# A change to a kernel

A Trainium2 kernel in Tile. Each change is traced through the code before it is run; then its result is given, and at the end why.

## The inputs

From the reference program:

~~~python
kernel_name = 'mk_recurrent_d4_jaxref_r8_f5cb34'
~~~

The reference program's inputs, by name, type and shape:

~~~text
L0_attn_X: float32 [2, 1024, 128]
L0_attn_Wq: float32 [2048, 128]
L0_attn_Wk: float32 [2048, 128]
L0_attn_Wv: float32 [2048, 128]
L0_attn_Wo: float32 [128, 2048]
L0_attn_lambda_q1: float32 [8, 128]
L0_attn_lambda_k1: float32 [8, 128]
L0_attn_lambda_q2: float32 [8, 128]
L0_attn_lambda_k2: float32 [8, 128]
L0_attn_rms_scale: float32 [256]
L0_ffn_w1_w: float32 [512, 128]
L0_ffn_w1_s: float32 [512]
L0_ffn_w2_w: float32 [512, 128]
L0_ffn_w2_s: float32 [512]
L0_ffn_h1_w: float32 [512, 512]
L0_ffn_h1_s: float32 [512]
L0_ffn_h2_w: float32 [512, 512]
L0_ffn_h2_s: float32 [512]
L0_ffn_w3_w: float32 [128, 512]
L0_ffn_w3_s: float32 [128]
L1_attn_W_qkv: float32 [384, 128]
L1_attn_W_o: float32 [128, 128]
L1_ffn_gate_w: float32 [8, 128]
L1_ffn_expert_w1: float32 [8, 128, 256]
L1_ffn_expert_w2: float32 [8, 256, 128]
L1_ffn_ln_gamma: float32 [128]
L1_ffn_ln_beta: float32 [128]
L2_attn_attn_circuit_params: float32 [16, 8]
L2_attn_ffn_circuit_params: float32 [16]
L2_attn_w1: float32 [512, 16]
L2_attn_b1: float32 [512]
L2_attn_w2: float32 [128, 512]
L2_attn_b2: float32 [128]
L2_attn_gamma1: float32 [128]
L2_attn_beta1: float32 [128]
L2_attn_gamma2: float32 [128]
L2_attn_beta2: float32 [128]
L2_ffn_gate_w: float32 [16, 128]
L2_ffn_Wg: float32 [16, 512, 128]
L2_ffn_Wu: float32 [16, 512, 128]
L2_ffn_Wd: float32 [16, 128, 512]
L2_ffn_Sg: float32 [256, 128]
L2_ffn_Su: float32 [256, 128]
L2_ffn_Sd: float32 [128, 256]
L3_attn_W1: float32 [128, 384]
L3_attn_b1: float32 [384]
L3_attn_W2: float32 [128, 128]
L3_attn_b2: float32 [128]
L3_ffn_kernel: float32 [128, 128]
L3_ffn_bias: float32 [128]
L3_ffn_a: float32 [128, 16]
L3_ffn_b: float32 [16, 128]
~~~

## The kernel

This version passes the check below. Parts that the changes do not touch are left out, as marked.

~~~python
import math
from contextlib import ExitStack
import numpy as np
import concourse.bass as bass
from concourse import mybir
from concourse.masks import make_identity
from concourse._compat import with_exitstack
F32 = mybir.dt.float32
BF16 = mybir.dt.bfloat16
I32 = mybir.dt.int32
AF = mybir.ActivationFunctionType
ALU = mybir.AluOpType
AX = mybir.AxisListType
PSUM = bass.MemoryType.PSUM
P = 128
B, S, D = 2, 1024, 128
NT = B * S // P
NG = NT // 4
EPS = 1e-5
H0, DH0, FF0 = 8, 128, 512
LAMBDA_INIT = 0.8 - 0.6 * math.exp(-0.3 * 1)
H1, DK, WIN = 16, 8, 64
E1, FF1 = 8, 256
KW = 192
NQ, FF2 = 16, 512
E2, I2, IS2 = 16, 512, 256
CAP = int(B * S * 2.0 / E2)
NEG_BIG = 1e10
QMAX = 7.0
RANK = 16
PV = {}
for _n, _w in (("rms", 2), ("w1_s", 4), ("w2_s", 4), ("h1_s", 4), ("h2_s", 4), ("b1", 4), ("bq", 4), ("bk", 4)):
    PV[_n] = (sum(w for _, w in PV.values()), _w)
BV = ("w3_s", "ln_g", "ln_b", "g1", "be1", "b2", "g2", "be2", "bv", "b2o")
WM = {}
for _n, _w in (
    ("qk1", 1024), ("v1", 128), ("o1", 128), ("gate1", E1),
    ("w2_2", 512), ("gate2", E2), ("sh", 768),
    ("qk3", 1024), ("v3", 128), ("o3", 128), ("kern", 128), ("lora_a", RANK),
):
    WM[_n] = (sum(w for _, w in WM.values()), _w)
NPV = sum(w for _, w in PV.values())
NWM = sum(w for _, w in WM.values())
class Ctx:
    pass
def copy_on(nc, which, out, in_):
    if which:
        nc.scalar.copy(out, in_)
    else:
        nc.vector.tensor_copy(out, in_)
def rsqrt(k, pool, out, in_, n):
    k.nc.gpsimd.tensor_tensor(out, in_, k.neg_half[:, :n], ALU.pow)
def normalise(k, pool, src, dst, gamma=None, beta=None, tag="ln"):
    nc = k.nc
    st = pool.tile([P, 4, 6], F32, tag=tag + "st", name="st")
    mv = pool.tile([P, 4, 2], F32, tag=tag + "mv", name="mv")
    ve = pool.tile([P, 4], F32, tag=tag + "ve", name="ve")
    rs = pool.tile([P, 4], F32, tag=tag + "rs", name="rs")
# ... lines 59 to 70 left out
def layernorm_in(k, li):
    nc, tc = k.nc, k.tc
    with (
        tc.tile_pool(name=f"ln{li}", bufs=3) as pool,
        tc.tile_pool(name=f"lnp{li}", bufs=4, space=PSUM) as pp,
    ):
        for g in range(NG):
            sl = slice(4 * g, 4 * g + 4)
            normalise(k, pool, k.x[:, sl, :], k.xn[:, sl, :])
            pt = pp.tile([P, 4, P], F32, tag="pt", name=f"pt{li}_{g}")
# ... lines 81 to 83 left out
def gate_residual(k, pool, t0, n, g, out=None):
    nc = k.nc
    sl = slice(t0, t0 + n)
    nc.gpsimd.tensor_tensor(g, g, k.s[:, sl, :], ALU.mult)
    nc.gpsimd.tensor_tensor(k.x[:, sl, :], k.x[:, sl, :], g, ALU.add)
    if out is not None:
        nc.sync.dma_start(out[:, sl, :], k.x[:, sl, :])
def l0_attention(k):
    nc, tc = k.nc, k.tc
    scaling = 1.0 / math.sqrt(DH0)
    with ExitStack() as ctx:
        wp = ctx.enter_context(tc.tile_pool(name="a0w", bufs=2))
        qkv = ctx.enter_context(tc.tile_pool(name="a0qkv", bufs=2))
        ep = ctx.enter_context(tc.tile_pool(name="a0e", bufs=2))
        tp = ctx.enter_context(tc.tile_pool(name="a0t", bufs=2))
        up = ctx.enter_context(tc.tile_pool(name="a0u", bufs=1))
        sp = ctx.enter_context(tc.tile_pool(name="a0s", bufs=4))
        p_sc = ctx.enter_context(tc.tile_pool(name="a0psc", bufs=2, space=PSUM))
        p_tr = ctx.enter_context(tc.tile_pool(name="a0ptr", bufs=2, space=PSUM))
        p_mm = ctx.enter_context(tc.tile_pool(name="a0pmm", bufs=2, space=PSUM))
        prod = sp.tile([P, 2, H0], F32, tag="prod", name="prod", bufs=1)
        nc.vector.tensor_tensor(prod, k.lam_in[:, 0::2, :], k.lam_in[:, 1::2, :], ALU.mult)
        pl = p_mm.tile([P, 512], F32, tag="mm", name="pl")
# ... lines 107 to 109 left out
        lam = sp.tile([P, 2, H0], F32, tag="lam", name="lam", bufs=1)
        nc.scalar.activation(lam.rearrange("p a h -> p (a h)"), pl[:, : 2 * H0], AF.Exp)
        neglam = sp.tile([P, H0], F32, tag="neglam", name="neglam", bufs=1)
        nc.vector.tensor_tensor(neglam, lam[:, 1, :], lam[:, 0, :], ALU.subtract)
        nc.vector.tensor_scalar(neglam, neglam, -LAMBDA_INIT, None, ALU.add)
        rms = sp.tile([P, 2], F32, tag="rms", name="rms", bufs=1)
        nc.vector.tensor_scalar(rms, k.pv("rms"), 1.0 - LAMBDA_INIT, None, ALU.mult)
        for h in range(H0):
            w = wp.tile([P, 3, 256], F32, tag="w", name=f"w0_{h}")
            nc.sync.dma_start(w, k.i["l0_qkv"][h].rearrange("p (a e) -> p a e", a=3))
            wo = wp.tile([P, 2, D], F32, tag="wo", name=f"wo0_{h}")
            nc.sync.dma_start(wo, k.i["l0_o"][h].rearrange("p (c d) -> p c d", c=2))
            for b in range(B):
                u = f"{h}_{b}"
                qT = qkv.tile([P, 2, S], F32, tag="qT", name=f"qT{u}")
                kT = qkv.tile([P, 2, S], F32, tag="kT", name=f"kT{u}")
                v = qkv.tile([P, 8, 256], F32, tag="v", name=f"v{u}")
                for m in range(2):
                    for n in range(2):
                        src = k.xnT[:, b * S + n * 512 : b * S + (n + 1) * 512]
                        pq = p_mm.tile([P, 512], F32, tag="mm", name=f"pq{u}_{m}{n}")
                        nc.tensor.matmul(pq, lhsT=w[:, 0, m * P : (m + 1) * P], rhs=src, start=True, stop=True)
                        nc.scalar.activation(qT[:, m, n * 512 : (n + 1) * 512], pq, AF.Copy, scale=scaling)
                        pk = p_mm.tile([P, 512], F32, tag="mm", name=f"pk{u}_{m}{n}")
                        nc.tensor.matmul(pk, lhsT=w[:, 1, m * P : (m + 1) * P], rhs=src, start=True, stop=True)
                        nc.vector.tensor_copy(kT[:, m, n * 512 : (n + 1) * 512], pk)
                for t in range(4):
                    pv = p_mm.tile([P, 2, 256], F32, tag="mm", name=f"pv{u}_{t}")
# ... lines 138 to 143 left out
                for hf in range(2):
                    uh = f"{u}_{hf}"
                    aT = tp.tile([P, 8, 512], F32, tag="aT", name=f"aT{uh}")
                    s1 = sp.tile([P, 4], F32, tag="s1", name=f"s1{uh}")
                    s2 = sp.tile([P, 4], F32, tag="s2", name=f"s2{uh}")
                    for qi in range(4):
                        q0 = hf * 512 + qi * P
                        e = []
                        for m in range(2):
                            ps = p_sc.tile([P, S], F32, tag="sc", name=f"sc{uh}_{qi}{m}")
# ... lines 154 to 161 left out
                            nm = sp.tile([P, 1], F32, tag=f"nm{m}", name=f"nm{uh}_{qi}{m}")
                            nc.vector.tensor_reduce(nm, ps, AX.X, ALU.max, negate=True)
                            em = ep.tile([P, S], F32, tag=f"e{m}", name=f"e{uh}_{qi}{m}")
# ... lines 165 to 167 left out
                        c = sp.tile([P, 1], F32, tag="c", name=f"c{uh}_{qi}")
# ... lines 169 to 173 left out
                        for a in range(2):
                            pt = p_tr.tile([P, 4, P], F32, tag="tr", name=f"tr{uh}_{qi}{a}")
# ... lines 176 to 179 left out
                    uT = up.tile([P, 2, 512], F32, tag="uT", name=f"uT{uh}")
                    sq = up.tile([P, 2, 512], F32, tag="sq", name=f"sq{uh}")
                    for d in range(2):
                        pu = p_mm.tile([P, 512], F32, tag="mm", name=f"pu{uh}_{d}")
# ... lines 184 to 189 left out
                    pm = p_mm.tile([P, 512], F32, tag="mm", name=f"pm{uh}")
                    po = p_mm.tile([P, 4, D], F32, tag="mm", name=f"po{uh}")
# ... lines 192 to 208 left out
                    fa = sp.tile([P, 4], F32, tag="fa", name=f"fa{uh}")
                    nc.vector.scalar_tensor_tensor(fa, s1, EPS, s1, ALU.mult, ALU.mult)
                    fv = sp.tile([P, 4], F32, tag="fv", name=f"fv{uh}")
                    nc.vector.scalar_tensor_tensor(fv, pm[:, 0:4], 1.0 / (2 * DH0), fa, ALU.mult, ALU.add)
                    f = sp.tile([P, 4], F32, tag="f", name=f"f{uh}")
# ... lines 214 to 222 left out
def l0_ffn(k, wf):
    nc, tc = k.nc, k.tc
    w12, hw, w3 = wf
    with (
        tc.tile_pool(name="f0", bufs=2) as pool,
        tc.tile_pool(name="f0t", bufs=3) as tmp,
        tc.tile_pool(name="f0p", bufs=8, space=PSUM) as pp,
    ):
        cur = pool.tile([P, 4, B * S], F32, tag="h", name="h0")
        for g in range(NG):
            cols = slice(g * 512, (g + 1) * 512)
            for j in range(4):
                pa = pp.tile([P, 512], F32, tag="mm", name=f"f0a{g}_{j}")
                nc.tensor.matmul(pa, lhsT=w12[:, 0, j * P : (j + 1) * P], rhs=k.xnT[:, cols], start=True, stop=True)
                pb = pp.tile([P, 512], F32, tag="mm", name=f"f0b{g}_{j}")
                nc.tensor.matmul(pb, lhsT=w12[:, 1, j * P : (j + 1) * P], rhs=k.xnT[:, cols], start=True, stop=True)
                a = tmp.tile([P, 512], F32, tag="a", name=f"f0s{g}_{j}")
                nc.scalar.activation(a, pa, AF.Silu, scale=k.pv("w1_s", j))
                nc.vector.scalar_tensor_tensor(cur[:, j, cols], pb, k.pv("w2_s", j), a, ALU.mult, ALU.mult)
        for l, sc in enumerate(("h1_s", "h2_s")):
            nxt = pool.tile([P, 4, B * S], F32, tag="h", name=f"h{l + 1}")
            for g in range(NG):
                cols = slice(g * 512, (g + 1) * 512)
                for j in range(4):
                    ph = pp.tile([P, 512], F32, tag="mm", name=f"f0h{l}_{g}_{j}")
# ... lines 248 to 253 left out
        for g in range(NG):
            po = pp.tile([P, 4, D], F32, tag="mm", name=f"f0o{g}")
# ... lines 256 to 261 left out
            y = tmp.tile([P, 4, D], F32, tag="y", name=f"f0y{g}")
# ... lines 263 to 265 left out
def l1_attention(k):
# ... lines 267 to 269 left out
    with ExitStack() as ctx:
        big = ctx.enter_context(tc.tile_pool(name="a1b", bufs=1))
        wk = ctx.enter_context(tc.tile_pool(name="a1w", bufs=2))
        ep = ctx.enter_context(tc.tile_pool(name="a1e", bufs=3))
        sp = ctx.enter_context(tc.tile_pool(name="a1s", bufs=4))
        p_sc = ctx.enter_context(tc.tile_pool(name="a1psc", bufs=2, space=PSUM))
        p_tr = ctx.enter_context(tc.tile_pool(name="a1ptr", bufs=2, space=PSUM))
        p_o = ctx.enter_context(tc.tile_pool(name="a1po", bufs=1, space=PSUM))
        p_m = ctx.enter_context(tc.tile_pool(name="a1pm", bufs=1, space=PSUM))
        masks = []
        for o in (0, half, 2 * half):
            m = big.tile([P, 2, KW], F32, tag=f"m{o}", name=f"mask{o}")
# ... lines 282 to 294 left out
        qT = big.tile([P, 4, B * S], F32, tag="qT", name="q1T")
        kT = big.tile([P, 4, B * S], F32, tag="kT", name="k1T")
        w = k.wm("qk1").rearrange("p (a g c) -> p a g c", a=2, g=4)
        for n in range(NG):
            cols = slice(n * 512, (n + 1) * 512)
            for g in range(4):
                pq = p_sc.tile([P, 2, 512], F32, tag="sc", name=f"q1p{n}_{g}")
# ... lines 302 to 305 left out
        for t in range(NT):
# ... lines 307 to 311 left out
            pv = p_m.tile([P, 2, D], F32, tag="m", name=f"v1p{t}")
            nc.tensor.matmul(pv[:, 0, :], lhsT=k.xnT[:, kc : kc + P], rhs=k.wm("v1"), start=True, stop=True)
            v = wk.tile([P, 3, D], F32, tag="v", name=f"v1_{t}")
# ... lines 315 to 322 left out
            po = p_o.tile([P, D], F32, tag="o", name=f"o1p{t}")
            ssum = sp.tile([P, H1], F32, tag="ss", name=f"ss{t}")
            for u in range(4):
                gg, ip = divmod(u, 2)
                ps = p_sc.tile([P, 4, 256], F32, tag="sc", name=f"sc1_{t}_{u}")
# ... lines 328 to 342 left out
                e = ep.tile([P, 2, 2, KW], F32, tag="e", name=f"e1_{t}_{u}")
# ... lines 344 to 351 left out
                nm = sp.tile([P, 4], F32, tag="nm", name=f"nm1_{t}_{u}")
# ... lines 353 to 363 left out
                pa = p_tr.tile([P, 4, P], F32, tag="tr", name=f"ta{t}_{u}")
# ... lines 365 to 367 left out
                pb = p_tr.tile([P, 2, P], F32, tag="tr", name=f"tb{t}_{u}")
                for ii in range(2):
                    nc.tensor.transpose(pb[:, ii, :], ep2[:, ii, P : 2 * P], k.ident)
                ea = ep.tile([P, 4, P], F32, tag="ea", name=f"ea{t}_{u}")
                nc.scalar.copy(ea, pa)
                eb = ep.tile([P, 2, P], F32, tag="eb", name=f"eb{t}_{u}")
# ... lines 374 to 380 left out
            rs = sp.tile([P, H1], F32, tag="rs", name=f"rs{t}")
            nc.vector.reciprocal(rs, ssum)
            o = wk.tile([P, H1, DK], F32, tag="o", name=f"o1_{t}")
# ... lines 384 to 387 left out
def attention_out(k, pool, pp, o, w, t, bias):
    nc = k.nc
    pt = pp.tile([P, P], F32, tag="m", name=f"aot{t}")
    nc.tensor.transpose(pt, o.rearrange("p h d -> p (h d)"), k.ident)
    oT = pool.tile([P, P], F32, tag="oT", name=f"aoT{t}")
    nc.scalar.copy(oT, pt)
    py = pp.tile([P, D], F32, tag="m", name=f"aoy{t}")
    nc.tensor.matmul(py, lhsT=oT, rhs=w, start=True, stop=True)
    if bias is None:
        nc.vector.tensor_copy(k.s[:, t, :], py)
    else:
        nc.vector.tensor_tensor(k.s[:, t, :], py, bias, ALU.add)
def softmax_parts(k, pool, pl, n):
    nc = k.nc
    mx = pool.tile([P, NT], F32, tag="gmx", name="gmx")
    nc.vector.tensor_reduce(mx, pl, AX.X, ALU.max)
    d = pool.tile([P, NT, n], F32, tag="gd", name="gd")
    nc.vector.tensor_tensor(d, pl, mx[:, :, None].to_broadcast([P, NT, n]), ALU.subtract)
    e = pool.tile([P, NT, n], F32, tag="ge", name="ge")
    nc.scalar.activation(e, d, AF.Exp)
    r = pool.tile([P, NT], F32, tag="gr", name="gr")
    nc.vector.tensor_reduce(r, e, AX.X, ALU.add)
    nc.vector.reciprocal(r, r)
    return d, e, r
def gate_logits(k, pp, w, n):
    nc = k.nc
    pl = pp.tile([P, NT, n], F32, tag="mm", name="gl")
    for t in range(NT):
        nc.tensor.matmul(pl[:, t, :], lhsT=k.xnT[:, t * P : (t + 1) * P], rhs=w, start=True, stop=True)
    return pl
def l1_ffn(k, w1, w2):
    nc, tc = k.nc, k.tc
    with (
        tc.tile_pool(name="f1g", bufs=1) as gp,
        tc.tile_pool(name="f1h", bufs=2) as hp,
        tc.tile_pool(name="f1t", bufs=3) as tmp,
        tc.tile_pool(name="f1p", bufs=8, space=PSUM) as pp,
    ):
        pl = gate_logits(k, pp, k.wm("gate1"), E1)
        d, e, r = softmax_parts(k, gp, pl, E1)
        rev = gp.tile([P, E1], F32, tag="rev", name="rev")
# ... lines 429 to 431 left out
        cand = gp.tile([P, NT, E1], F32, tag="cand", name="cand")
        nc.vector.tensor_scalar(cand, d, 0.0, None, ALU.is_ge)
        nc.vector.tensor_tensor(cand, cand, rev[:, None, :].to_broadcast([P, NT, E1]), ALU.mult)
        first = gp.tile([P, NT], F32, tag="first", name="first")
        nc.vector.tensor_reduce(first, cand, AX.X, ALU.max)
        wt = gp.tile([P, NT, E1], F32, tag="wt", name="wt")
        nc.vector.tensor_tensor(wt, cand, first[:, :, None].to_broadcast([P, NT, E1]), ALU.is_equal)
        tv = gp.tile([P, NT], F32, tag="tv", name="tv")
# ... lines 440 to 443 left out
        acc = gp.tile([P, NT, D], F32, tag="acc", name="acc1")
        for ex in range(E1):
            h = hp.tile([P, 2, B * S], F32, tag="h", name=f"h1_{ex}")
            for n in range(NG):
                cols = slice(n * 512, (n + 1) * 512)
                for c in range(2):
                    ph = pp.tile([P, 512], F32, tag="mm", name=f"f1h{ex}_{n}_{c}")
# ... lines 451 to 454 left out
            for n in range(NG):
                py = pp.tile([P, 4, D], F32, tag="mm", name=f"f1y{ex}_{n}")
# ... lines 457 to 468 left out
        for n in range(NG):
            y = tmp.tile([P, 4, D], F32, tag="y", name=f"f1z{n}")
# ... lines 471 to 473 left out
def accumulate(k, acc, py, w, first):
    if first:
        k.nc.vector.tensor_scalar(acc, py, w, None, ALU.mult)
    else:
        k.nc.vector.scalar_tensor_tensor(acc, py, w, acc, ALU.mult, ALU.add)
def cosine(k, pool, out, in_, n, tag):
    nc = k.nc
    big = 1.5 * 2.0**23
    hi = float(np.float32(6.28125))
    lo = 2.0 * math.pi - hi
    kk = pool.tile([P, n], F32, tag=tag, name="kk")
    nc.vector.tensor_scalar(kk, in_, 1.0 / (2.0 * math.pi), 0.25, ALU.mult, ALU.add)
    nc.vector.tensor_scalar(kk, kk, big, big, ALU.add, ALU.subtract)
    nc.vector.scalar_tensor_tensor(out, kk, -hi, in_, ALU.mult, ALU.add)
    nc.vector.scalar_tensor_tensor(out, kk, -lo, out, ALU.mult, ALU.add)
    nc.vector.tensor_scalar(out, out, -4.712388, 1.5707961, ALU.max, ALU.min)
    nc.scalar.activation(out, out, AF.Sin, bias=k.half_pi)
def l2_attention(k):
    nc, tc = k.nc, k.tc
    with (
        tc.tile_pool(name="a2", bufs=1) as pool,
        tc.tile_pool(name="a2t", bufs=2) as tmp,
        tc.tile_pool(name="a2p", bufs=3, space=PSUM) as pp,
        tc.tile_pool(name="a2q", bufs=2, space=PSUM) as pq,
    ):
        x1 = pool.tile([P, NT, D], F32, tag="x1", name="x1")
        q = pool.tile([P, NT, NQ], F32, tag="q", name="q2")
        qT = pool.tile([NQ, B * S], F32, tag="qT", name="q2T")
        h = pool.tile([P, 4, B * S], F32, tag="h", name="h2")
        for n in range(NG):
            sl = slice(4 * n, 4 * n + 4)
            c = tmp.tile([P, 4, D], F32, tag="c", name=f"c2_{n}")
# ... lines 506 to 513 left out
        qi = pool.tile([P, NT, NQ], F32, tag="qi", name="q2i")
# ... lines 515 to 520 left out
        for n in range(NG):
            pt = pq.tile([NQ, 4, P], F32, tag="t", name=f"q2t{n}")
# ... lines 523 to 525 left out
        for n in range(NG):
            cols = slice(n * 512, (n + 1) * 512)
            for j in range(4):
                ph = pp.tile([P, 512], F32, tag="mm", name=f"h2p{n}_{j}")
# ... lines 530 to 532 left out
        for n in range(NG):
            sl = slice(4 * n, 4 * n + 4)
            py = pp.tile([P, 4, D], F32, tag="mm", name=f"y2p{n}")
# ... lines 536 to 541 left out
            y = tmp.tile([P, 4, D], F32, tag="y", name=f"y2_{n}")
# ... lines 543 to 545 left out
def choose_tokens(k, pool, pp, p):
    nc = k.nc
    thr = pool.tile([P, E2], I32, tag="thr", name="thr")
    nc.vector.memset(thr, 0)
    def flat(a):
        return a.rearrange("p t e -> p (t e)")
    def count(mask, name):
        pc = pp.tile([P, NT, E2], F32, tag="sel", name=f"pc{name}")
        nc.tensor.matmul(flat(pc), lhsT=k.ones_h, rhs=flat(mask), start=True, stop=True)
        c = pool.tile([P, E2], F32, tag="cnt", name=f"cnt{name}", bufs=2)
        nc.vector.tensor_reduce(c, pc.rearrange("p t e -> p e t"), AX.X, ALU.add)
        return pc, c
    for bit in range(29, -1, -1):
        cand = pool.tile([P, E2], I32, tag="cnd", name=f"cnd{bit}", bufs=2)
        nc.vector.tensor_scalar(cand, thr, 1 << bit, None, ALU.bitwise_or)
        mask = pool.tile([P, NT, E2], BF16, tag="msk", name=f"msk{bit}", bufs=2)
# ... lines 562 to 564 left out
        _, c = count(mask, str(bit))
        inc = pool.tile([P, E2], I32, tag="inc", name=f"inc{bit}", bufs=2)
# ... lines 567 to 569 left out
    gt = pool.tile([P, NT, E2], BF16, tag="gt", name="gt")
    nc.vector.tensor_tensor(gt, p, tb, ALU.is_gt)
    eq = pool.tile([P, NT, E2], BF16, tag="eq", name="eq")
    nc.vector.tensor_tensor(eq, p, tb, ALU.is_equal)
    _, ngt = count(gt, "gt")
    need = pool.tile([P, E2], F32, tag="need", name="need")
    nc.vector.tensor_scalar(need, ngt, -1.0, float(CAP), ALU.mult, ALU.add)
    tot, _ = count(eq, "eq")
    before = pool.tile([P, NT, E2], F32, tag="bef", name="before")
# ... lines 579 to 581 left out
    pb = pp.tile([P, NT, E2], F32, tag="sel", name="pbef")
# ... lines 583 to 587 left out
    wt = pool.tile([P, NT, E2], F32, tag="wt", name="wt2")
    nc.vector.tensor_tensor(wt, before, p, ALU.mult)
    return wt
def l2_ffn(k):
    nc, tc = k.nc, k.tc
    with (
        tc.tile_pool(name="f2g", bufs=1) as gp,
        tc.tile_pool(name="f2w", bufs=3) as wp,
        tc.tile_pool(name="f2h", bufs=2) as hp,
        tc.tile_pool(name="f2t", bufs=3) as tmp,
        tc.tile_pool(name="f2p", bufs=4, space=PSUM) as pp,
        tc.tile_pool(name="f2y", bufs=2, space=PSUM) as py_,
        tc.tile_pool(name="f2s", bufs=2, space=PSUM) as ps_,
    ):
        pl = gate_logits(k, pp, k.wm("gate2"), E2)
        _, e, r = softmax_parts(k, gp, pl, E2)
        nc.vector.tensor_tensor(e, e, r[:, :, None].to_broadcast([P, NT, E2]), ALU.mult)
        wt = choose_tokens(k, gp, ps_, e)
        acc = gp.tile([P, NT, D], F32, tag="acc", name="acc2")
        for ex in range(-1, E2):
# ... lines 608 to 610 left out
            else:
                w = wp.tile([P, 3 * I2], F32, tag="w", name=f"w2_{ex}")
                nc.sync.dma_start(w, k.i["l2_e"][ex])
            w = w.rearrange("p (a c d) -> p a c d", a=3, d=P)
            h = hp.tile([P, 4, B * S], F32, tag="h", name=f"h2_{ex}")
            for n in range(NG):
                cols = slice(n * 512, (n + 1) * 512)
                for j in range(nj):
                    pg = pp.tile([P, 512], F32, tag="mm", name=f"f2g{ex}_{n}_{j}")
                    nc.tensor.matmul(pg, lhsT=w[:, 0, j, :], rhs=k.xnT[:, cols], start=True, stop=True)
                    pu = pp.tile([P, 512], F32, tag="mm", name=f"f2u{ex}_{n}_{j}")
                    nc.tensor.matmul(pu, lhsT=w[:, 1, j, :], rhs=k.xnT[:, cols], start=True, stop=True)
                    a = tmp.tile([P, 512], F32, tag="a", name=f"f2a{ex}_{n}_{j}")
                    nc.scalar.activation(a, pg, AF.Gelu)
                    nc.vector.tensor_tensor(h[:, j, cols], pu, a, ALU.mult)
            for n in range(NG):
                py = py_.tile([P, 4, D], F32, tag="y", name=f"f2y{ex}_{n}")
# ... lines 628 to 642 left out
        for n in range(NG):
            y = tmp.tile([P, 4, D], F32, tag="y", name=f"f2z{n}")
            nc.scalar.activation(y, acc[:, 4 * n : 4 * n + 4, :], AF.Silu)
            gate_residual(k, tmp, 4 * n, 4, y)
def l3_attention(k):
    nc, tc = k.nc, k.tc
    scale = 1.0 / math.sqrt(DK)
    with ExitStack() as ctx:
        big = ctx.enter_context(tc.tile_pool(name="a3b", bufs=1))
        wk = ctx.enter_context(tc.tile_pool(name="a3w", bufs=2))
        ep = ctx.enter_context(tc.tile_pool(name="a3e", bufs=3))
        sp = ctx.enter_context(tc.tile_pool(name="a3s", bufs=4))
        p_sc = ctx.enter_context(tc.tile_pool(name="a3psc", bufs=2, space=PSUM))
        p_tr = ctx.enter_context(tc.tile_pool(name="a3ptr", bufs=2, space=PSUM))
        p_o = ctx.enter_context(tc.tile_pool(name="a3po", bufs=1, space=PSUM))
        p_m = ctx.enter_context(tc.tile_pool(name="a3pm", bufs=1, space=PSUM))
        causal = big.tile([P, P], F32, tag="causal", name="causal")
        nc.gpsimd.memset(causal, 0.0)
        nc.gpsimd.affine_select(
            out=causal, in_=causal, compare_op=ALU.is_ge, fill=-NEG_BIG, base=0, pattern=[[-1, P]], channel_multiplier=1
        )
        qT = big.tile([P, 4, B * S], F32, tag="qT", name="q3T")
        kT = big.tile([P, 4, B * S], F32, tag="kT", name="k3T")
        v = big.tile([P, NT, D], F32, tag="v", name="v3")
        w = k.wm("qk3").rearrange("p (a g c) -> p a g c", a=2, g=4)
        bq = sp.tile([P, 4], F32, tag="bq", name="bq", bufs=1)
        nc.vector.tensor_scalar(bq, k.pv("bq"), scale, None, ALU.mult)
        for n in range(NG):
            cols = slice(n * 512, (n + 1) * 512)
            for g in range(4):
                pq = p_sc.tile([P, 2, 512], F32, tag="sc", name=f"q3p{n}_{g}")
# ... lines 674 to 676 left out
                nc.vector.tensor_scalar(kT[:, g, cols], pq[:, 1, :], k.pv("bk", g), None, ALU.add)
            pv = p_tr.tile([P, 4, D], F32, tag="tr", name=f"v3p{n}")
# ... lines 679 to 683 left out
            nc.vector.tensor_tensor(
                v[:, 4 * n : 4 * n + 4, :], pv, k.bv("bv")[:, None, :].to_broadcast([P, 4, D]), ALU.add
            )
        for t in range(NT):
            b, qt = divmod(t, S // P)
            L = (qt + 1) * P
            ns = 2 if L <= 512 else 1
            qc = slice(t * P, (t + 1) * P)
            po = p_o.tile([P, D], F32, tag="o", name=f"o3p{t}")
            ssum = sp.tile([P, H1], F32, tag="ss", name=f"ss3_{t}")
            for h0 in range(0, H1, ns):
                ps = p_sc.tile([P, ns, 1024 // ns], F32, tag="sc", name=f"sc3_{t}_{h0}")
                for j in range(ns):
                    g, i = divmod(h0 + j, 4)
                    for c0 in range(0, L, 512):
                        c1 = min(c0 + 512, L)
                        nc.tensor.matmul(
                            ps[:, j, c0:c1],
                            lhsT=qT[32 * i : 32 * i + DK, g, qc],
                            rhs=kT[32 * i : 32 * i + DK, g, b * S + c0 : b * S + c1],
                            start=True,
                            stop=True,
                        )
                nc.vector.tensor_tensor(
                    ps[:, :, L - P : L], ps[:, :, L - P : L], causal[:, None, :].to_broadcast([P, ns, P]), ALU.add
                )
                nm = sp.tile([P, ns], F32, tag="nm", name=f"nm3_{t}_{h0}")
                nc.vector.tensor_reduce(nm, ps[:, :, 0:L], AX.X, ALU.max, negate=True)
                e = ep.tile([P, ns, L], F32, tag="e", name=f"e3_{t}_{h0}")
                for j in range(ns):
                    nc.scalar.activation(
                        e[:, j, :],
                        ps[:, j, 0:L],
                        AF.Exp,
                        bias=nm[:, j : j + 1],
                        accum_out=ssum[:, h0 + j : h0 + j + 1],
                    )
                eT = ep.tile([P, ns * (qt + 1), P], F32, tag="eT", name=f"eT3_{t}_{h0}")
                ef = e.rearrange("p s (a c) -> p (s a) c", c=P)
                nblk = ns * (qt + 1)
                for a0 in range(0, nblk, 4):
                    na = min(4, nblk - a0)
                    pt = p_tr.tile([P, na, P], F32, tag="tr", name=f"tr3_{t}_{h0}_{a0}")
                    for a in range(na):
                        nc.tensor.transpose(pt[:, a, :], ef[:, a0 + a, :], k.ident)
                    copy_on(nc, (a0 // 4 + h0 // ns) % 2, eT[:, a0 : a0 + na, :], pt)
                for j in range(ns):
                    hc = slice((h0 + j) * DK, (h0 + j + 1) * DK)
                    for a in range(qt + 1):
                        nc.tensor.matmul(
                            po[:, hc],
                            lhsT=eT[:, j * (qt + 1) + a, :],
                            rhs=v[:, b * 8 + a, hc],
                            start=(a == 0),
                            stop=(a == qt),
                        )
            rs = sp.tile([P, H1], F32, tag="rs", name=f"rs3_{t}")
            nc.vector.reciprocal(rs, ssum)
            o = wk.tile([P, H1, DK], F32, tag="o", name=f"o3_{t}")
            nc.vector.tensor_tensor(
                o, po.rearrange("p (h d) -> p h d", h=H1), rs[:, :, None].to_broadcast([P, H1, DK]), ALU.mult
            )
            attention_out(k, wk, p_m, o, k.wm("o3"), t, k.bv("b2o"))
def l3_ffn(k, out):
    nc, tc = k.nc, k.tc
    big = 1.5 * 2.0**23
    with (
        tc.tile_pool(name="f3", bufs=1) as pool,
        tc.tile_pool(name="f3t", bufs=4) as tmp,
        tc.tile_pool(name="f3p", bufs=6, space=PSUM) as pp,
    ):
        w = k.wm("kern")
        am = pool.tile([P, 1], F32, tag="am", name="am")
        nc.vector.tensor_reduce(am, w, AX.X, ALU.max, apply_absolute_value=True)
        pa = pp.tile([P, 512], F32, tag="mm", name="amT")
        nc.tensor.transpose(pa[0:1, 0:P], am, k.ident)
        a1 = pool.tile([1, 1], F32, tag="a1", name="a1")
        nc.vector.tensor_reduce(a1, pa[0:1, 0:P], AX.X, ALU.max)
        pb = pp.tile([P, 512], F32, tag="mm", name="amB")
        nc.tensor.matmul(pb[:, 0:1], lhsT=k.ones[0:1, :], rhs=a1, start=True, stop=True)
        sc = pool.tile([P, 1], F32, tag="sc", name="qsc")
        nc.vector.tensor_scalar(sc, pb[:, 0:1], 1.0 / QMAX, None, ALU.mult)
        rsc = pool.tile([P, 1], F32, tag="rsc", name="qrsc")
        nc.vector.reciprocal(rsc, sc)
        wq = pool.tile([P, D], F32, tag="wq", name="wq")
        nc.vector.tensor_scalar(wq, w, rsc, big, ALU.mult, ALU.add)
        nc.vector.tensor_scalar(wq, wq, big, -8.0, ALU.subtract, ALU.max)
        nc.vector.tensor_scalar(wq, wq, 7.0, sc, ALU.min, ALU.mult)
        zT = pool.tile([RANK + 1, B * S], F32, tag="zT", name="zT")
        nc.gpsimd.memset(zT, 1.0)
        for n in range(NG):
            cols = slice(n * 512, (n + 1) * 512)
            pz = pp.tile([P, 512], F32, tag="mm", name=f"pz{n}")
            nc.tensor.matmul(pz[0:RANK, :], lhsT=k.wm("lora_a"), rhs=k.xnT[:, cols], start=True, stop=True)
            nc.vector.tensor_copy(zT[0:RANK, cols], pz[0:RANK, :])
        for n in range(NG):
            py = pp.tile([P, 4, D], F32, tag="mm", name=f"f3y{n}")
            for i in range(4):
                tok = slice((4 * n + i) * P, (4 * n + i + 1) * P)
                nc.tensor.matmul(py[:, i, :], lhsT=k.xnT[:, tok], rhs=wq, start=True, stop=False)
                nc.tensor.matmul(py[:, i, :], lhsT=zT[:, tok], rhs=k.lora_b, start=False, stop=True)
            y = tmp.tile([P, 4, D], F32, tag="y", name=f"f3z{n}")
            nc.scalar.activation(y, py, AF.Silu)
            gate_residual(k, tmp, 4 * n, 4, y, out)
@with_exitstack
def recurrent_kernel(ctx: ExitStack, tc, ins, out, layers=(0, 1, 2, 3)):
# ... lines 790 to 792 left out
    cp = ctx.enter_context(tc.tile_pool(name="const", bufs=1))
    ap = ctx.enter_context(tc.tile_pool(name="acts", bufs=1))
    k.x = ap.tile([P, NT, D], F32, tag="x", name="x")
    k.xn = ap.tile([P, NT, D], F32, tag="xn", name="xn")
    k.xnT = ap.tile([P, B * S], F32, tag="xnT", name="xnT")
    k.s = ap.tile([P, NT, D], F32, tag="s", name="s")
# ... lines 799 to 801 left out
    k.ident = cp.tile([P, P], F32, tag="ident", name="ident")
    make_identity(nc, k.ident)
    k.ones = cp.tile([P, P], F32, tag="ones", name="ones")
    nc.vector.memset(k.ones, 1.0)
    k.neg_half = cp.tile([P, 4], F32, tag="neg_half", name="neg_half")
    nc.vector.memset(k.neg_half, -0.5)
    k.half_pi = cp.tile([P, 1], F32, tag="half_pi", name="half_pi")
    nc.vector.memset(k.half_pi, math.pi / 2)
    k.ones_h = cp.tile([P, P], BF16, tag="ones_h", name="ones_h")
    nc.vector.memset(k.ones_h, 1.0)
    k.tri_h = cp.tile([P, P], BF16, tag="tri_h", name="tri_h")
# ... lines 813 to 815 left out
    pv = cp.tile([P, NPV], F32, tag="pv", name="pv")
    nc.scalar.dma_start(pv, ins["pv"])
    k.lam_in = cp.tile([P, 4, H0], F32, tag="lam_in", name="lam_in")
    nc.scalar.dma_start(k.lam_in, ins["lam"].rearrange("p (a h) -> p a h", a=4))
    bv = cp.tile([P, len(BV), D], F32, tag="bv", name="bv")
    nc.gpsimd.dma_start(bv.rearrange("p a d -> p (a d)"), ins["bv"].partition_broadcast(P))
    wm = cp.tile([P, NWM], F32, tag="wm", name="wm")
    nc.gpsimd.dma_start(wm, ins["wm"])
    k.w1_2 = cp.tile([NQ, FF2], F32, tag="w1_2", name="w1_2")
    nc.gpsimd.dma_start(k.w1_2, ins["l2_w1"])
    k.lora_b = cp.tile([RANK + 1, D], F32, tag="lora_b", name="lora_b")
    nc.gpsimd.dma_start(k.lora_b, ins["l3_b"])
    def pv_of(name, j=None):
        at, n = PV[name]
        return pv[:, at : at + n] if j is None else pv[:, at + j : at + j + 1]
    def wm_of(name):
        at, n = WM[name]
        return wm[:, at : at + n]
    k.pv, k.wm = pv_of, wm_of
    k.bv = lambda name: bv[:, BV.index(name), :]
    o = out.rearrange("b (t p) d -> p (b t) d", p=P)
    for li in layers:
        layernorm_in(k, li)
        if li == 0:
            with tc.tile_pool(name="w0f", bufs=1, side="right") as wp:
                w12 = wp.tile([P, 2, FF0], F32, tag="w12", name="w12")
                nc.gpsimd.dma_start(w12, ins["l0_w12"].rearrange("p (a f) -> p a f", a=2))
                hw = wp.tile([P, 2, 4, FF0], F32, tag="hw", name="hw")
                nc.gpsimd.dma_start(hw, ins["l0_h"].rearrange("p (l c f) -> p l c f", l=2, c=4))
                w3 = wp.tile([P, 4, D], F32, tag="w3", name="w3")
# ... lines 846 to 848 left out
        elif li == 1:
            with tc.tile_pool(name="w1f", bufs=1, side="right") as wp:
                w1 = wp.tile([P, E1, FF1], F32, tag="w1", name="ew1")
                nc.gpsimd.dma_start(w1, ins["l1_w1"].rearrange("e d f -> d e f"))
                w2 = wp.tile([P, E1, 2, D], F32, tag="w2", name="ew2")
# ... lines 854 to 865 left out
def padded_heads(w):
    out = np.zeros((w.shape[0], 4, 4, 32), w.dtype)
    out[..., :DK] = w.reshape(w.shape[0], 4, 4, DK)
    return out.reshape(w.shape[0], 512)
def chunked(w):
    n = w.shape[1]
    return w.reshape(-1, P, n).transpose(1, 0, 2).reshape(P, -1)
def packed(a):
# ... lines 874 to 893 left out
    def expert(g, u, d):
        return np.concatenate([g.T, u.T, chunked(d.T)], axis=1)
# ... lines 896 to 901 left out
    m["o3"] = a["L3_attn_W2"]
# ... lines 903 to 905 left out
    def columns(v):
        return v.reshape(-1, P).T
# ... lines 908 to 914 left out
    rows = {
        "w3_s": a["L0_ffn_w3_s"],
        "ln_g": a["L1_ffn_ln_gamma"],
        "ln_b": a["L1_ffn_ln_beta"],
        "g1": a["L2_attn_gamma1"],
        "be1": a["L2_attn_beta1"],
# ... lines 921 to 930 left out
def kernel(**inputs):
# ... lines 932 to 936 left out
    for name, a in packed(inputs).items():
        arrays[f"in_{name}"] = a
        ins[name] = nc.dram_tensor(f"in_{name}", a.shape, mybir.dt.from_np(a.dtype), kind="ExternalInput").ap()
    out = nc.dram_tensor("out", (B, S, D), F32, kind="ExternalOutput").ap()
# ... lines 941 to 945 left out
~~~

## The check

Each version is built for the chip and then run in the instruction-level simulator with its race detector on. The run must end, and the outputs must be finite and agree with the reference within bounds. A version can fail by a data race, a semaphore race, a deadlock, NaN or inf, wrong values, a read of memory that it has not written, or a refusal by the build. The simulator fills memory that was never written with NaN and refuses most reads of bytes that still belong to an earlier tile. Tile gives a tile its slot at its first write; tiles of one tag take their slots in the order in which the code first writes them, while other ready work may be reordered; a deadlock over slots is found when the kernel is built.

## Change 1, to the kernel above

~~~diff
--- before.py
+++ after.py
@@ -36,7 +36,7 @@
 for _n, _w in (
     ("qk1", 1024), ("v1", 128), ("o1", 128), ("gate1", E1),
     ("w2_2", 512), ("gate2", E2), ("sh", 768),
-    ("qk3", 1024), ("v3", 128), ("o3", 128), ("kern", 128), ("lora_a", RANK),
+    ("qk3", 1024), ("v3", 128), ("o3", 512), ("kern", 128), ("lora_a", RANK),
 ):
     WM[_n] = (sum(w for _, w in WM.values()), _w)
 NPV = sum(w for _, w in PV.values())
@@ -644,106 +644,194 @@
             y = tmp.tile([P, 4, D], F32, tag="y", name=f"f2z{n}")
             nc.scalar.activation(y, acc[:, 4 * n : 4 * n + 4, :], AF.Silu)
             gate_residual(k, tmp, 4 * n, 4, y)
+def head_rows(k, pool):
+    nc = k.nc
+    ind = pool.tile([P, 1], F32, tag="ind", name="ind")
+    nc.vector.tensor_reduce(ind, k.ident[:, DK::32], AX.X, ALU.add)
+    sel = pool.tile([P, P], F32, tag="sel", name="sel")
+    nc.vector.tensor_copy(
+        sel.rearrange("p (i c) -> p i c", i=4), k.ident[:, DK::32][:, :, None].to_broadcast([P, 4, 32])
+    )
+    return ind, sel
 def l3_attention(k):
     nc, tc = k.nc, k.tc
     scale = 1.0 / math.sqrt(DK)
     with ExitStack() as ctx:
         big = ctx.enter_context(tc.tile_pool(name="a3b", bufs=1))
         wk = ctx.enter_context(tc.tile_pool(name="a3w", bufs=2))
-        ep = ctx.enter_context(tc.tile_pool(name="a3e", bufs=3))
+        on_ = ctx.enter_context(tc.tile_pool(name="a3n", bufs=2))
+        ep = ctx.enter_context(tc.tile_pool(name="a3e", bufs=4))
         sp = ctx.enter_context(tc.tile_pool(name="a3s", bufs=4))
-        p_sc = ctx.enter_context(tc.tile_pool(name="a3psc", bufs=2, space=PSUM))
-        p_tr = ctx.enter_context(tc.tile_pool(name="a3ptr", bufs=2, space=PSUM))
+        p_s = ctx.enter_context(tc.tile_pool(name="a3ps", bufs=2, space=PSUM))
+        p_t = ctx.enter_context(tc.tile_pool(name="a3pt", bufs=2, space=PSUM))
         p_o = ctx.enter_context(tc.tile_pool(name="a3po", bufs=1, space=PSUM))
         p_m = ctx.enter_context(tc.tile_pool(name="a3pm", bufs=1, space=PSUM))
-        causal = big.tile([P, P], F32, tag="causal", name="causal")
-        nc.gpsimd.memset(causal, 0.0)
-        nc.gpsimd.affine_select(
-            out=causal, in_=causal, compare_op=ALU.is_ge, fill=-NEG_BIG, base=0, pattern=[[-1, P]], channel_multiplier=1
-        )
+        zero = big.tile([P, P], F32, tag="zero", name="zero")
+        nc.gpsimd.memset(zero, 0.0)
+        masks = []
+        for name, step, mul in (("cqk", -1, 1), ("ckq", 1, -1)):
+            m = big.tile([P, P], BF16, tag=name, name=name)
+            nc.gpsimd.affine_select(
+                out=m, in_=zero, compare_op=ALU.is_ge, fill=-NEG_BIG, base=0, pattern=[[step, P]], channel_multiplier=mul
+            )
+            masks.append(m)
+        mqk, mkq = masks
+        ident_h = big.tile([P, P], BF16, tag="ident_h", name="ident_h")
+        nc.vector.tensor_copy(ident_h, k.ident)
+        ind, sel = head_rows(k, big)
         qT = big.tile([P, 4, B * S], F32, tag="qT", name="q3T")
         kT = big.tile([P, 4, B * S], F32, tag="kT", name="k3T")
-        v = big.tile([P, NT, D], F32, tag="v", name="v3")
+        v = big.tile([P, NT, H1, 32], F32, tag="v", name="v3")
+        nc.gpsimd.memset(v, 0.0)
+        nc.gpsimd.memset(v[:, :, :, DK : DK + 1], 1.0)
+        nms = []
+        for j in range(2):
+            nm = big.tile([P, 4, 4, 32], F32, tag=f"nm{j}", name=f"nm3_{j}")
+            nc.gpsimd.memset(nm, 0.0)
+            nms.append(nm)
         w = k.wm("qk3").rearrange("p (a g c) -> p a g c", a=2, g=4)
         bq = sp.tile([P, 4], F32, tag="bq", name="bq", bufs=1)
         nc.vector.tensor_scalar(bq, k.pv("bq"), scale, None, ALU.mult)
+        bk = sp.tile([P, 4], F32, tag="bk", name="bk", bufs=1)
+        nc.vector.tensor_scalar(bk, k.pv("bk"), ind, None, ALU.add)
         for n in range(NG):
             cols = slice(n * 512, (n + 1) * 512)
             for g in range(4):
-                pq = p_sc.tile([P, 2, 512], F32, tag="sc", name=f"q3p{n}_{g}")
+                pq = p_t.tile([P, 2, 512], F32, tag="st", name=f"q3p{n}_{g}")
                 nc.tensor.matmul(pq[:, 0, :], lhsT=w[:, 0, g, :], rhs=k.xnT[:, cols], start=True, stop=True)
                 nc.tensor.matmul(pq[:, 1, :], lhsT=w[:, 1, g, :], rhs=k.xnT[:, cols], start=True, stop=True)
                 nc.scalar.activation(qT[:, g, cols], pq[:, 0, :], AF.Identity, scale=scale, bias=bq[:, g : g + 1])
-                nc.vector.tensor_scalar(kT[:, g, cols], pq[:, 1, :], k.pv("bk", g), None, ALU.add)
-            pv = p_tr.tile([P, 4, D], F32, tag="tr", name=f"v3p{n}")
+                nc.vector.tensor_scalar(kT[:, g, cols], pq[:, 1, :], bk[:, g : g + 1], None, ALU.add)
+            pv = p_s.tile([P, 4, D], F32, tag="s", name=f"v3p{n}")
             for i in range(4):
                 t = 4 * n + i
                 nc.tensor.matmul(
                     pv[:, i, :], lhsT=k.xnT[:, t * P : (t + 1) * P], rhs=k.wm("v3"), start=True, stop=True
                 )
             nc.vector.tensor_tensor(
-                v[:, 4 * n : 4 * n + 4, :], pv, k.bv("bv")[:, None, :].to_broadcast([P, 4, D]), ALU.add
+                v[:, 4 * n : 4 * n + 4, :, 0:DK],
+                pv.rearrange("p t (h d) -> p t h d", h=H1),
+                k.bv("bv").rearrange("p (h d) -> p h d", h=H1)[:, None, :, :].to_broadcast([P, 4, H1, DK]),
+                ALU.add,
             )
-        for t in range(NT):
-            b, qt = divmod(t, S // P)
-            L = (qt + 1) * P
-            ns = 2 if L <= 512 else 1
-            qc = slice(t * P, (t + 1) * P)
-            po = p_o.tile([P, D], F32, tag="o", name=f"o3p{t}")
-            ssum = sp.tile([P, H1], F32, tag="ss", name=f"ss3_{t}")
-            for h0 in range(0, H1, ns):
-                ps = p_sc.tile([P, ns, 1024 // ns], F32, tag="sc", name=f"sc3_{t}_{h0}")
-                for j in range(ns):
-                    g, i = divmod(h0 + j, 4)
-                    for c0 in range(0, L, 512):
-                        c1 = min(c0 + 512, L)
+        def maxima(b, c, g, nm):
+            u = f"{b}{c}{g}"
+            for tt in range(4):
+                q0 = b * S + (4 * c + tt) * P
+                full = 512 * c
+                r = (tt + 1) * P
+                hb = 512 // r if r < 512 else 1
+                if c:
+                    nf = sp.tile([P, 4], F32, tag="nf", name=f"nf{u}{tt}")
+                    nr = sp.tile([P, 4], F32, tag="nr", name=f"nr{u}{tt}")
+                    for i in range(4):
+                        ps = p_s.tile([P, 512], F32, tag="s", name=f"sf{u}{tt}{i}")
                         nc.tensor.matmul(
-                            ps[:, j, c0:c1],
-                            lhsT=qT[32 * i : 32 * i + DK, g, qc],
-                            rhs=kT[32 * i : 32 * i + DK, g, b * S + c0 : b * S + c1],
+                            ps,
+                            lhsT=qT[32 * i : 32 * i + DK, g, q0 : q0 + P],
+                            rhs=kT[32 * i : 32 * i + DK, g, b * S : b * S + 512],
                             start=True,
                             stop=True,
                         )
-                nc.vector.tensor_tensor(
-                    ps[:, :, L - P : L], ps[:, :, L - P : L], causal[:, None, :].to_broadcast([P, ns, P]), ALU.add
+                        nc.vector.tensor_reduce(nf[:, i : i + 1], ps, AX.X, ALU.max, negate=True)
+                for i0 in range(0, 4, hb):
+                    n = min(hb, 4 - i0)
+                    ps = p_s.tile([P, n, r], F32, tag="s", name=f"sr{u}{tt}{i0}")
+                    for i in range(n):
+                        nc.tensor.matmul(
+                            ps[:, i, r - P : r], lhsT=ident_h, rhs=mqk, start=(i == 0), stop=False, skip_group_check=True
+                        )
+                    for i in range(n):
+                        nc.tensor.matmul(
+                            ps[:, i, :],
+                            lhsT=qT[32 * (i0 + i) : 32 * (i0 + i) + DK, g, q0 : q0 + P],
+                            rhs=kT[32 * (i0 + i) : 32 * (i0 + i) + DK, g, b * S + full : b * S + full + r],
+                            start=False,
+                            stop=(i == n - 1),
+                            skip_group_check=True,
+                        )
+                    out = nr[:, i0 : i0 + n] if c else nm[:, tt, i0 : i0 + n, DK]
+                    nc.vector.tensor_reduce(out, ps, AX.X, ALU.max, negate=True)
+                if c:
+                    nc.vector.tensor_tensor(nm[:, tt, :, DK], nf, nr, ALU.min)
+            pt = p_m.tile([P, 512], F32, tag="m", name=f"nmT{u}")
+            for tt in range(4):
+                nc.tensor.transpose(
+                    pt[:, tt * P : (tt + 1) * P], nm[:, tt, :, :].rearrange("p i c -> p (i c)"), k.ident
                 )
-                nm = sp.tile([P, ns], F32, tag="nm", name=f"nm3_{t}_{h0}")
-                nc.vector.tensor_reduce(nm, ps[:, :, 0:L], AX.X, ALU.max, negate=True)
-                e = ep.tile([P, ns, L], F32, tag="e", name=f"e3_{t}_{h0}")
-                for j in range(ns):
-                    nc.scalar.activation(
-                        e[:, j, :],
-                        ps[:, j, 0:L],
-                        AF.Exp,
-                        bias=nm[:, j : j + 1],
-                        accum_out=ssum[:, h0 + j : h0 + j + 1],
+            dst = qT[:, g, b * S + 512 * c : b * S + 512 * (c + 1)]
+            nc.vector.tensor_tensor(dst, dst, pt, ALU.add)
+        def attend(b, c, g, oT):
+            u = f"{b}{c}{g}"
+            po = p_o.tile([P, 512], F32, tag="o", name=f"o3p{u}")
+            q0 = b * S + 512 * c
+            nk = 4 * (c + 1)
+            for kt in range(nk):
+                n0 = max(0, kt * P - 512 * c)
+                diag = kt >= 4 * c
+                for pr in range(2):
+                    ps = p_t.tile([P, 2, 512], F32, tag="st", name=f"st{u}{kt}{pr}")
+                    if diag:
+                        for j in range(2):
+                            nc.tensor.matmul(
+                                ps[:, j, n0 : n0 + P], lhsT=ident_h, rhs=mkq, start=True, stop=False, skip_group_check=True
+                            )
+                    for j in range(2):
+                        rows = slice(32 * (2 * pr + j), 32 * (2 * pr + j) + DK + 1)
+                        nc.tensor.matmul(
+                            ps[:, j, n0:512],
+                            lhsT=kT[rows, g, b * S + kt * P : b * S + (kt + 1) * P],
+                            rhs=qT[rows, g, q0 + n0 : q0 + 512],
+                            start=not diag,
+                            stop=True,
+                            skip_group_check=True,
+                        )
+                    e = ep.tile([P, 2, 512], F32, tag="e", name=f"e3{u}{kt}{pr}")
+                    nc.scalar.activation(e[:, :, n0:512], ps[:, :, n0:512], AF.Exp)
+                    for j in range(2):
+                        i = 2 * pr + j
+                        nc.tensor.matmul(
+                            po[32 * i : 32 * i + 32, n0:512],
+                            lhsT=v[:, b * 8 + kt, 4 * g + i, :],
+                            rhs=e[:, j, n0:512],
+                            start=(kt == 0),
+                            stop=(kt == nk - 1),
+                            skip_group_check=True,
+                        )
+            ou = wk.tile([P, 512], F32, tag="ou", name=f"ou{u}")
+            nc.scalar.copy(ou, po)
+            pr_ = p_m.tile([P, 512], F32, tag="m", name=f"su{u}")
+            nc.tensor.matmul(pr_, lhsT=sel, rhs=ou, start=True, stop=True)
+            rec = wk.tile([P, 512], F32, tag="rec", name=f"rec{u}")
+            nc.vector.reciprocal(rec, pr_)
+            nc.gpsimd.tensor_tensor(oT[:, g, :], ou, rec, ALU.mult)
+        def project(b, c, oT):
+            wo = k.wm("o3").rearrange("p (g d) -> p g d", g=4)
+            t0 = b * 8 + 4 * c
+            py = p_m.tile([P, 4, D], F32, tag="m", name=f"y3{b}{c}")
+            for tt in range(4):
+                for g in range(4):
+                    nc.tensor.matmul(
+                        py[:, tt, :],
+                        lhsT=oT[:, g, tt * P : (tt + 1) * P],
+                        rhs=wo[:, g, :],
+                        start=(g == 0),
+                        stop=(g == 3),
                     )
-                eT = ep.tile([P, ns * (qt + 1), P], F32, tag="eT", name=f"eT3_{t}_{h0}")
-                ef = e.rearrange("p s (a c) -> p (s a) c", c=P)
-                nblk = ns * (qt + 1)
-                for a0 in range(0, nblk, 4):
-                    na = min(4, nblk - a0)
-                    pt = p_tr.tile([P, na, P], F32, tag="tr", name=f"tr3_{t}_{h0}_{a0}")
-                    for a in range(na):
-                        nc.tensor.transpose(pt[:, a, :], ef[:, a0 + a, :], k.ident)
-                    copy_on(nc, (a0 // 4 + h0 // ns) % 2, eT[:, a0 : a0 + na, :], pt)
-                for j in range(ns):
-                    hc = slice((h0 + j) * DK, (h0 + j + 1) * DK)
-                    for a in range(qt + 1):
-                        nc.tensor.matmul(
-                            po[:, hc],
-                            lhsT=eT[:, j * (qt + 1) + a, :],
-                            rhs=v[:, b * 8 + a, hc],
-                            start=(a == 0),
-                            stop=(a == qt),
-                        )
-            rs = sp.tile([P, H1], F32, tag="rs", name=f"rs3_{t}")
-            nc.vector.reciprocal(rs, ssum)
-            o = wk.tile([P, H1, DK], F32, tag="o", name=f"o3_{t}")
             nc.vector.tensor_tensor(
-                o, po.rearrange("p (h d) -> p h d", h=H1), rs[:, :, None].to_broadcast([P, H1, DK]), ALU.mult
+                k.s[:, t0 : t0 + 4, :], py, k.bv("b2o")[:, None, :].to_broadcast([P, 4, D]), ALU.add
             )
-            attention_out(k, wk, p_m, o, k.wm("o3"), t, k.bv("b2o"))
+        units = [(b, c, g) for b in range(B) for c in range(2) for g in range(4)]
+        oT = None
+        maxima(*units[0], nms[0])
+        for j, (b, c, g) in enumerate(units):
+            if j + 1 < len(units):
+                maxima(*units[j + 1], nms[(j + 1) % 2])
+            if g == 0:
+                oT = on_.tile([P, 4, 512], F32, tag="oT", name=f"oT3_{b}{c}")
+            attend(b, c, g, oT)
+            if g == 3:
+                project(b, c, oT)
 def l3_ffn(k, out):
     nc, tc = k.nc, k.tc
     big = 1.5 * 2.0**23
@@ -899,7 +987,7 @@
     b1 = a["L3_attn_b1"].reshape(1, H1, 3, DK)
     m["qk3"] = np.concatenate([padded_heads(w1[:, :, 0]), padded_heads(w1[:, :, 1])], axis=1)
     m["v3"] = w1[:, :, 2].reshape(D, D)
-    m["o3"] = a["L3_attn_W2"]
+    m["o3"] = chunked(padded_heads(a["L3_attn_W2"].T).T)
     m["kern"] = a["L3_ffn_kernel"]
     m["lora_a"] = a["L3_ffn_a"]
     r["l3_b"] = np.concatenate([a["L3_ffn_b"], a["L3_ffn_bias"][None]], axis=0)
~~~

### Trace

1. The hunks in order.
- `WM`: `"o3"` grows from 128 to 512 columns, and `wm` grows by 1536 bytes per partition.
- `head_rows`: new `ind` [P,1] and `sel` [P,P], both built from `k.ident[:, DK::32]`.
- Pools: SBUF `a3n`, `a3e` with bufs=4; PSUM `p_s` (2), `p_t` (2), `p_o` (1), `p_m` (1).
- Constants: `zero`, BF16 `mqk`, `mkq`, `ident_h`; `v` becomes [P,16,16,32]; `nm0`, `nm1`; `bk` gains `ind`.
- `maxima`: negated row maxima, transposed and added into `qT`.
- `attend`: transposed scores in `p_t`, Exp, accumulation in `po`, normalisation into `oT`.
- `project` and the unit loop: write `k.s`.
- `packed`: `o3` is padded to 32 rows per head and chunked.

2. PSUM space. Tag `s` is at most [P,512] fp32, one bank, times 2. Tag `st` is [P,2,512], two banks, times 2. Tags `o` and `m` take one each. The total is 2+4+1+1 = 8 banks, which fits exactly.

3. SBUF space, bytes per partition. Constants: `NWM` = 1024+128+128+8+512+16+768+1024+128+512+128+16 = 4392 columns, 17568 bytes; `bv` 5120; `w1_2` 2048; the rest about 2.5 KiB. `acts` is 32768. In `l3_attention`: `qT`, `kT` and `v` 32768 each, `nm` 4096, masks and `sel` about 1.8 KiB, `wk` 2×2×2048, `a3n` 16384, `a3e` 16384. That comes to roughly 205,000 bytes against about 213,000 usable. The other layers grow by only 1536 bytes. Space does not refuse the build.

4. Are the helper rows right? `ident[:, 8::32]` selects columns 8, 40, 72, 104, so `ind` is 1 on those partitions. `padded_heads` leaves columns 8..31 of each head zero; the packing of `bq` and `bk` is left out. With zero padding, `kT` row 32i+8 is 1 and `qT` row 32i+8 is 0. `sel[p, 32i+c] = ident[p, 32i+8]`, so `sel.T @ ou` copies row 32i+8 over its quadrant. That row holds the sum of `e`, since `v[:, :, :, DK : DK + 1]` is 1. Every name is written before its first read, `nm` by a whole memset.

5. Masks. The passing `causal` keeps p − j ≥ 0 with p the query. `mqk` has the same parameters. `mkq` keeps j − p ≥ 0 with p the key and j the query, the transposed condition. Rounding −1e10 to bf16 does not matter to Exp.

6. `maxima`, group shapes. `hb = 512 // r if r < 512 else 1` gives:
- tt=0: r=128, hb=4, one tile [P,4,128], 2048 bytes per partition.
- tt=1: r=256, hb=2, two tiles [P,2,256].
- tt=2: r=384, hb=1, tiles [P,1,384].
- tt=3: r=512, hb=1, tiles [P,1,512].

Each tile is one bank of tag `s`.

7. Written-bits in `maxima`, tt=1. Mask matmul i=0 has `start=True` and writes columns 128..255. The Trainium skill, "PSUM — Partial Sum Buffer", states that a first matmul clears the bits of the whole bank on the quadrants it writes, and that later ones overwrite where the bit is clear and add where it is set. Mask i=1 overwrites columns 384..511. The score matmul for i=0 overwrites 0..127 and adds onto 128..255. The values come out right and all columns are written before the reduce.

8. Which PE rows do the score matmuls use? `lhsT=qT[32 * (i0 + i) : 32 * (i0 + i) + DK, g, ...]` and the matching `rhs` start at partition 32·(i0+i) with 8 rows. The Trainium skill, "TensorE: Matmul & The Clock Gate", states that the start partition of the operands fixes the row tile, and that small-K matmuls in different row groups run concurrently, starting a few nanoseconds apart. In the first call, `maxima(0,0,0)` with tt=0 and n=4, the loop `for i in range(n)` issues four matmuls back to back from row tiles 0, 32, 64 and 96. They write `ps[:, 0, :]` to `ps[:, 3, :]`, which are columns 0..127, 128..255, 256..383 and 384..511 of one bank on all 128 partitions.

9. Does anything keep those four apart? They are all TensorE instructions with no other engine's instruction between them, and their columns are disjoint, so no data dependency joins them. Tile gives two TensorE instructions queue order only. The Trainium skill, "PSUM — Partial Sum Buffer", warns that different row tiles may not access one bank at once, that software must synchronise them, and that two such writes of one tiling mode to one bank and quadrant raise the collision error at 4 or more fp32 columns per matmul. Program-order start and end do not remove the overlap in between. The old code avoided this: with `ns = 2` each head had `1024 // ns` = 512 columns, its own bank, and `ns` was 1 otherwise. The new loop places four row tiles in one bank at tt=0 and two at tt=1, in every unit. This is a PSUM bank conflict with no line that closes it.

10. The `if c:` branch. Each head i gets a fresh `p_s` tile of one bank. Heads i and i+2 reuse a slot only after the reduce releases it, so these writes are ordered.

11. `attend` scores. `ps[:, j, ...]` puts j=0 and j=1 in separate banks, so row tiles 2pr and 2pr+1 do not share one. For c=0: kt=0 gives n0=0, kt=3 gives n0=384; for c=1, kt=3 is not diagonal with n0=0 and `start=True`, and kt=7 gives n0=384. On diagonal blocks the mask clears the bank, and the score adds onto n0..n0+127 and overwrites the rest. Exp reads only `n0:512`, all of it written. Nine rows give q·k − max.

12. `po`. Head i writes quadrant i from a full 128-row `lhsT`, so these are column tiles on disjoint partitions. `start=(kt == 0)` clears only that quadrant and covers columns 0..511. Later kt add onto `n0:512`. The four groups are independent, and `nc.scalar.copy(ou, po)` reads a fully written bank.

13. In-place `qT` update. `maxima` reads rows 0..7 of each quadrant and adds `pt`, which is nonzero only on rows 32i+8. Each (b,c,g) slice is updated once, before its `attend`. `nms` alternate and column `DK` is rewritten in full each time.

14. Slots. Tag `m` is first written in the order nmT(0), nmT(1), su(0), nmT(2), and so on, with y3 after su(3). Each is released by a reader that needs no later `m` tile. No cycle forms.

15. `project`. `o3` is [512,128] chunked to [p,g,d], with zero rows where `oT` holds 1 or 0. GpSimd reads only SBUF `ou` and `rec`. The diagonal term keeps each sum near 1 or above, so the reciprocal is finite.

16. Weighing. Space, initialisation, written-bits and arithmetic close. The open fault is step 9: unsynchronised writes from different row tiles into one bank, certain on every schedule from the first `maxima` call. A builder refusal of some new operand form, or of this same conflict, is possible but not shown by the printed lines. The forecast is a failure as a PSUM bank conflict.

Verdict before the run: it fails with a data race (chance of passing: 14 in 100).

### Result

The version failed with a data race.

~~~text
PsumBankConflict: PSUM bank conflict (core 0): PE WRITE(sr00000_15143) and the earlier PE WRITE(sr00000_15143) both use PSUM bank 0, partitions 0-31, and nothing orders them: the earlier instruction is PE instruction #6652 and engine PE is only synchronized with PE instructions through #6635. PSUM collision: two Tensor Engine matmuls from different row tiles (stationary operands at SBUF partitions 0 and 32, tiling mode 32x128) write the same PSUM bank quadrant (partitions 0-127 and 0-127) without ordering. The PE array runs different row tiles of one tiling mode concurrently; on trn2 this is NRT error 1004 (PSUM_COLLISION) at 4 or more fp32 columns per matmul and silently wrong sums at 1-2 columns.
Prior Instruction I-15148 :  PE Matmult out=[dt.float32@sr00000_15143_set:[[512, 128], [1, 128]]] in=[dt.float32@k3T_15027_set:[[8192, 8], [1, 128]], dt.float32@q3T_15026_set:[[8192, 8], [1, 128]]] start_tensor_calc=False stop_tensor_calc=False tile_size=(32, 128) tile_position=(0, 0) 
Current Instruction I-15149 :  PE Matmult out=[dt.float32@sr00000_15143_set+128:[[512, 128], [1, 128]]] in=[dt.float32@k3T_15027_set+262144:[[8192, 8], [1, 128]], dt.float32@q3T_15026_set+262144:[[8192, 8], [1, 128]]] start_tensor_calc=False stop_tensor_calc=False tile_size=(32, 128) tile_position=(32, 0) 
~~~

## Trying a fix

Step 9 found this fault. Tile `sr00000` is its tt=0 case: I-15148 at tile_position (0, 0) and I-15149 at (32, 0) write bank 0, the latter 128 columns on. A repair needs one row tile per bank, at tt=1 too, so `hb` must be 1.

~~~diff
--- before.py
+++ after.py
@@ -721,5 +721,5 @@
                 full = 512 * c
                 r = (tt + 1) * P
-                hb = 512 // r if r < 512 else 1
+                hb = 1
                 if c:
                     nf = sp.tile([P, 4], F32, tag="nf", name=f"nf{u}{tt}")
~~~

With `hb = 1` each head's scores get their own `p_s` tile, and the bank is reused only after its reduce. The shape [P,1,r] already served tt=2 and tt=3, and no memory is added. The mask matmul still shares a bank with its head's scores, a full-height one before a row tile, a pair the message does not name. The later `attend` and `project` have not been seen to run, which is the main remaining risk. Chance of passing: 83 in 100.

The patched version passed the check.

The run confirms that giving each head's scores a bank of their own removes the conflict, and that `attend` and `project` then pass the check; the patched version was not run on a chip. It does not test tt=0 and tt=1 separately. The "must" before the run was too strong: an explicit order between the matmuls of different row tiles would also be a repair. The patch cures the fault. It gives up packing several heads into one bank for one shared reduce: tt=0 goes from one tile to four, tt=1 from two to four.

## Why change 1 failed

The rule comes from the Trainium skill, "PSUM — Partial Sum Buffer": different row tiles may not access one bank at once, and software must synchronise them. The earlier kernel was protected by `1024 // ns`, which gave each head its own banks.

A chip would be harmed too: each matmul writes 128 columns, and page and message give error 1004 at 4 or more (not run on a chip).

The trace in hindsight. Steps 8 and 9 decided it, and they hold. Step 15 gives a wrong reason for a right conclusion: the term that keeps each sum near 1 or above is that of the row's maximum, which `maxima` subtracts and which need not lie on the diagonal. The result settles the doubt of step 16: the build accepted the space and the operand forms, and the conflict surfaced in the run. Step 4 rested on the left-out packing of `bq` and `bk`; the pass of the patched version agrees with it. Step 3 rested on pools whose lifetimes are partly left out.

To carry over. When a change packs several small-K matmuls into one PSUM tile, compare the start partition of each `lhsT` with the bank it writes. Back-to-back matmuls from different row tiles of one tiling mode that write the same 32-partition quadrant need separate banks or an explicit order, even on disjoint columns.
